# A change to a kernel

A Trainium2 kernel in raw Bass. Each change is traced through the code before it is run; then its result is given, and at the end why.

## The inputs

From the reference program:

~~~python
kernel_name = 'mk_conv_attn_hybrid_d2_conv_nhwc128_8b78d5'
~~~

The reference program's inputs, by name, type and shape:

~~~text
x: float32 [4, 32, 128, 128]
L0_conv_key_w: float32 [1, 16, 16, 9, 2]
L0_conv_key_skip_w: float32 [1, 16]
L0_conv_key_skip_b: float32 [16]
L0_conv_query_w: float32 [1, 16, 16, 9, 2]
L0_conv_query_skip_w: float32 [1, 16]
L0_conv_query_skip_b: float32 [16]
L0_conv_value_w: float32 [1, 16, 16, 9, 2]
L0_conv_value_skip_w: float32 [1, 16]
L0_conv_value_skip_b: float32 [16]
L0_conv_proj_w: float32 [16, 1, 32, 17, 2]
L0_conv_proj_skip_w: float32 [16, 1]
L0_conv_proj_skip_b: float32 [1]
L0_conv_norm1_g: float32 [1]
L0_conv_norm1_b: float32 [1]
L0_conv_attn_norm_g: float32 [1]
L0_conv_attn_norm_b: float32 [1]
L0_conv_norm2_g: float32 [1]
L0_conv_norm2_b: float32 [1]
L0_conv_mixer_w1: float32 [1, 1, 32, 17, 2]
L0_conv_mixer_skip_w1: float32 [1, 1]
L0_conv_mixer_skip_b1: float32 [1]
L0_conv_mixer_norm_g1: float32 [1]
L0_conv_mixer_norm_b1: float32 [1]
L0_conv_mixer_w2: float32 [1, 1, 32, 17, 2]
L0_conv_mixer_skip_w2: float32 [1, 1]
L0_conv_mixer_skip_b2: float32 [1]
L0_conv_mixer_norm_g2: float32 [1]
L0_conv_mixer_norm_b2: float32 [1]
L0_conv_mixer_out_g: float32 [1]
L0_conv_mixer_out_b: float32 [1]
L1_attn_rotation_params: float32 [16384]
L1_attn_entangle_params: float32 [16384]
L1_attn_Wq: float32 [128, 128]
L1_attn_Wk: float32 [128, 128]
L1_attn_Wv: float32 [128, 128]
L1_ffn_router_w: float32 [128, 8]
L1_ffn_router_b: float32 [8]
L1_ffn_expert_w: float32 [8, 128, 128]
L1_ffn_expert_b: float32 [8, 128]
~~~

## The kernel

This version passes the check below. Parts that the changes do not touch are left out, as marked.

~~~python
from contextlib import ExitStack
import numpy as np
import concourse.bass as bass
from concourse import mybir
F32 = mybir.dt.float32
F32R = mybir.dt.float32r
F16 = mybir.dt.float16
ALU = mybir.AluOpType
ACT = mybir.ActivationFunctionType
AX = mybir.AxisListType
P = 128
NB, NT, NH, NW = 4, 32, 128, 128
NI = NB * NT
# ... lines 14 to 17 left out
FM = 2 * K17
ROWS = 2 * K17
NM = ROWS * K17
# ... lines 21 to 23 left out
GRP = 4
# ... lines 25 to 30 left out
D = 128
# ... lines 32 to 35 left out
EXPERTS = 8
# ... lines 37 to 41 left out
def tables():
# ... lines 43 to 52 left out
    low = np.zeros((ROWS, K17))
# ... lines 54 to 56 left out
    low[0, 0] = 1
# ... lines 58 to 75 left out
    parts = [('ident', np.eye(P)), ('tie', on_all(tie)), ('house', house), ('pick', pick), ('dft', dft), ('rows', idft), ('cols', idft * twice),
             ('batch', batch), ('low', lowm.reshape(len(MT), P).T), ('var', on_all(var)),
             ('three', three.reshape(P, 3 * P))]
    at, where = 0, {}
# ... lines 80 to 91 left out
    def step(self, ins):
        ins.then_inc(self.sem, 1)
        self.n += 1
        self.eng.wait_ge(self.sem, self.off + self.n)
    def enter(self, it, per):
        self.before, self.per = self.n, per
# ... lines 98 to 102 left out
def reached(eng, sem, value):
    if not (isinstance(value, int) and value <= 0):
        eng.wait_ge(sem, value)
# ... lines 106 to 108 left out
def semaphores(nc, held, stage, names):
    made = {n: nc.alloc_semaphore(f"{stage}_{n}") for n in names.split()}
    held.extend(made.values())
    return Names(made)
def memory(nc, ctx, where):
    m = Views()
    def sb(scope, name, shape, dtype=F32):
        return scope.enter_context(nc.sbuf_tensor(name, shape, dtype))
# ... lines 117 to 119 left out
    m.ident = keep[:, 0:P]
    m.tie = keep[:, slice(*where['tie'])].rearrange("p (i j) -> p i j", i=EXPERTS)
    m.house = keep[:, slice(*where['house'])]
    m.pick = keep[:, slice(*where['pick'])]
# ... lines 124 to 130 left out
    m.ps = [m.pair[i // 2][:, i % 2 * 512:i % 2 * 512 + 512] for i in range(8)]
    shared = sb(ctx, "row_stats_and_image_stage", [P, 2 * GRP * NW])
    m.st = shared[:, 0:6 * NI].rearrange("p (t s) -> p t s", s=6)
    with ExitStack() as l0:
        m.a = sb(l0, "images_a", [P, NI, NW])
# ... lines 136 to 142 left out
        m.rows, m.cols, m.batch, m.low, m.var = tab('rows', FM), tab('cols', FM), tab('batch'), tab('low'), tab('var')
# ... lines 144 to 156 left out
        m.coefH, m.coefL = (g[0:FM, 2 * NI * FM // 4 * i:2 * NI * FM // 4 * (i + 1)].bitcast(F16)
                            .rearrange("p (t x) -> p t x", t=NI) for i in (0, 1))
        m.modes = sb(l0, "modes", [P, 2, NM])
        r = sb(l0, "transposed", [P, 1920])
        m.turned = r[:, :]
# ... lines 162 to 177 left out
    m.square = m.turned[:, 1920 - FM * FM:]
# ... lines 179 to 193 left out
    with ExitStack() as l1:
        m.fk = sb(l1, "token_factors", [P, 4, NI])
# ... lines 196 to 202 left out
        m.wt = sb(l1, "weights", [P, 2, QW])
# ... lines 204 to 221 left out
        m.rden = sb(l1, "reciprocals", [P, 8])
        m.fs = sb(l1, "scales", [P, 4])
        m.raw = sb(l1, "raw_maps", [P, 5, D])
        m.rawT = sb(l1, "raw_maps_turned", [P, 5, D])
        m.both = sb(l1, "both_maps", [P, 3 * D])
        m.housed = sb(l1, "reflected_maps", [P, 3 * D])
        m.housedT = sb(l1, "reflected_maps_turned", [P, 2 * D])
        m.ones = sb(l1, "ones", [P, P])
        m.dump = sb(l1, "dump", [P, D])
        m.size = sb(l1, "sizes", [P, 12])
        m.root = sb(l1, "roots", [P, 8])
# ... lines 233 to 240 stand in the diff
        m.gate = sb(l2, "gates", [P, NI, EXPERTS])
        m.pb = sb(l2, "scaled", [P, 3, 4, D])
        m.half = sb(l2, "scaled_halves", [P, 2, 2, D])
        m.one = sb(l2, "scaled_sum", [P, 2, D])
        m.u = sb(l2, "residual_and_scaled", [P, 4, D])
        m.y = sb(l2, "group_result", [P, 2, GRP, D])
        m.fac = sb(l2, "row_factors", [P, 4, NI])
        m.g1 = sb(l2, "gate_sums", [P, 2, 8 * GRP])
        m.logit = sb(l2, "logits", [P, 8 * GRP, EXPERTS])
        m.ex = sb(l2, "exponentials", [P, 8 * GRP, EXPERTS])
        m.cnt = sb(l2, "ranks", [P, 8 * GRP, EXPERTS])
        m.win = sb(l2, "wins", [P, 8 * GRP, EXPERTS])
        m.rank = sb(l2, "first_ranks", [P, EXPERTS])[:, :]
    return m
def stage_tokens(nc, held, m, ins, tok, const):
    s = semaphores(nc, held, "tokens", "tables x weights cleared scalars v sums averaged added rooted stored ready split")
# ... lines 257 to 259 left out
    with nc.Block() as block:
# ... lines 261 to 269 left out
        def _(pool):
            pool.memset(m.wraw, 0.0).then_inc(s.cleared, 1)
            pool.memset(m.mixw, 0.0).then_inc(s.cleared, 1)
            pool.memset(m.turned, 0.0)
# ... lines 274 to 276 left out
            pool.tensor_copy(m.colsH, m.cols).then_inc(s.split, 1)
            pool.wait_ge(s.split, 2)
            pool.tensor_tensor(m.rowsL, m.three, m.rowsH, ALU.subtract).then_inc(s.split, 1)
            pool.tensor_tensor(m.colsL, m.cols, m.colsH, ALU.subtract).then_inc(s.split, 1)
            pool.wait_ge(s.split, 4)
        @block.scalar
        def _(act):
# ... lines 284 to 286 left out
            act.wait_ge(s.cleared, 2)
            with nc.allow_non_contiguous_dma(reason="skip weights and biases, a few numbers"):
# ... lines 289 to 293 left out
                for i, n in enumerate(['query', 'key', 'value', 'proj']):
                    w = ins[f'L0_conv_{n}_skip_w'].rearrange("a b -> (a b)")
                    act.dma_start(m.skips[:, 16 * i:16 * i + 16], w.partition_broadcast(P)).then_inc(s.scalars, 16)
                    if n == 'proj':
                        w = ins['L0_conv_proj_w'][:, 0]
                        act.dma_start(m.wraw[48:64, 0:16], w[:, 0:16]).then_inc(s.weights, 16)
                        act.dma_start(m.wraw[48:64, K17 + 1:ROWS], w[:, 31:15:-1]).then_inc(s.weights, 16)
# ... lines 301 to 304 left out
                    act.dma_start(m.wraw[16 * i:16 * i + 16, 0:8, 0:9], w[:, 0:8]).then_inc(s.weights, 16)
                    act.dma_start(m.wraw[16 * i:16 * i + 16, K17 + 1:K17 + 9, 0:9], w[:, 15:7:-1])\
                        .then_inc(s.weights, 16)
                load_mixer(act, m, ins, 1, s.weights)
            act.wait_ge(s.added, 1)
            act.activation(m.spare[:, 320:352], m.spare[:, 320:352], ACT.Sqrt).then_inc(s.rooted, 1)
            act.wait_ge(s.added, 2)
            act.activation(m.col[:, 4:5], m.col[:, 3:4], ACT.Sqrt).then_inc(s.rooted, 1)
            act.wait_ge(s.tables, 48)
            act.wait_ge(s.weights, 16 * 10)
# ... lines 315 to 323 left out
        def _(vec):
            c = Chain(vec, s.v)
            gs = m.spare[:, 0:192].rearrange("p (g k) -> p g k", g=32)
            two, mean, var, rstd, work = (m.spare[:, 192 + 32 * i:224 + 32 * i] for i in (0, 1, 5, 4, 6))
# ... lines 328 to 342 left out
            c.step(vec.tensor_reduce(work, sq, AX.X, ALU.add))
            c.step(vec.tensor_scalar(work, work, 0.5, None, ALU.mult))
            c.step(vec.tensor_tensor(var, gs[:, :, 2], gs[:, :, 5], ALU.add))
            vec.scalar_tensor_tensor(out=var, in0=var, scalar=1.0 / 512, in1=work, op0=ALU.mult, op1=ALU.add)\
# ... lines 347 to 349 left out
            vec.wait_ge(s.rooted, 1)
# ... lines 351 to 369 left out
            vec.wait_ge(s.rooted, 2)
# ... lines 371 to 379 left out
def stage_forward(nc, held, m, tok):
    s = semaphores(nc, held, "forward", "in0 in1 in2 in3 first copied second scaled v")
# ... lines 382 to 385 left out
    with nc.Block() as block:
# ... lines 387 to 397 left out
        def _(pe):
            def body(it):
                for u in range(UN):
# ... lines 401 to 406 left out
                    mm.then_inc(s.first, 1)
# ... lines 408 to 410 left out
            pe.wait_ge(s.copied, NG)
# ... lines 412 to 418 left out
        def _(act):
            with act.Fori(0, NG // UN) as it:
                for u in range(UN):
                    g = it * UN + u
                    act.wait_ge(s.first, g + 1)
                    act.copy(m.half33[:, bass.ds(g * GRP, GRP), :],
                             m.ps[u % 2][:, 0:GRP * FQ].rearrange("p (t x) -> p t x", t=GRP)).then_inc(s.copied, 1)
# ... lines 426 to 442 left out
    c.step(vec.scalar_tensor_tensor(out=im[:, 0:K17], in0=sc, scalar=-1.0, in1=cs, op0=ALU.mult, op1=ALU.subtract))
def stage_modes(nc, held, m):
    s = semaphores(nc, held, "modes", "v modes weights high turned copied gram")
# ... lines 446 to 455 left out
    with nc.Block() as block:
        @block.vector
        def _(vec):
# ... lines 459 to 472 left out
            vec.drain().then_inc(s.weights, 1)
# ... lines 474 to 496 left out
            vec.drain().then_inc(s.high, 1)
# ... lines 498 to 502 left out
        def _(pe):
            for i, bank in enumerate(banks):
                if i == 0:
                    pe.wait_ge(s.weights, 1)
# ... lines 507 to 511 left out
                mm.then_inc(s.turned, 1)
            pe.wait_ge(s.high, 1)
            for r, cs in enumerate(hbanks):
# ... lines 515 to 518 left out
                mm.then_inc(s.turned, 1)
            for k in range(HC):
                pe.wait_ge(s.copied, len(banks) + k // 4 + 1)
# ... lines 522 to 524 left out
        def _(act):
            for i, bank in enumerate(banks):
                act.wait_ge(s.turned, i + 1)
                for j, (_, n, dst, wide, _) in enumerate(bank):
                    ins = act.copy(dst, m.ps[i % NBK][0:n, j * P:j * P + wide])
                ins.then_inc(s.copied, 1)
            for r, cs in enumerate(hbanks):
                i = len(banks) + r
                act.wait_ge(s.turned, i + 1)
                act.copy(m.gramT[:, cs[0]:cs[-1] + 1, :].rearrange("p c t -> p (c t)"),
                         m.ps[i % NBK][:, 0:P * len(cs)]).then_inc(s.copied, 1)
def stage_weights(nc, held, m):
    s = semaphores(nc, held, "weights", "v")
# ... lines 538 to 593 left out
def stage_scores(nc, held, m):
    s = semaphores(nc, held, "scores", "v a p0 p1 p2 p3 used done sub exp cleared probs turned copied mixed mixc")
# ... lines 596 to 598 left out
    with nc.Block() as block:
        def operands(k, j):
            a, part = left[j]
            return over(m.modesT[:, k, part, :], 1, HEADS), over(a[:, k, :], 2, P)
        @block.vector
        def _(vec):
# ... lines 605 to 618 left out
            vec.wait_ge(s.exp, 1)
# ... lines 620 to 622 left out
            vec.wait_ge(s.cleared, 2)
# ... lines 624 to 640 left out
        def _(pool):
# ... lines 642 to 647 left out
            pool.memset(m.probD, 0.0).then_inc(s.cleared, 1)
            pool.memset(m.mixD, 0.0).then_inc(s.cleared, 1)
        @block.scalar
        def _(act):
            for k in range(LOWT):
                if k:
                    act.wait_ge(s.used, 4 * (k - 1) + 4)
                a, part = left[3]
# ... lines 656 to 659 left out
            act.activation(m.expo, m.score, ACT.Exp).then_inc(s.exp, 1)
            for i in range(4):
                act.wait_ge(s.turned, i + 1)
                act.copy(m.probT[:, 4 * i:4 * i + 4, :].rearrange("p h t -> p (h t)"), m.ps[1 + i][:, :])\
                    .then_inc(s.copied, 1)
        @block.tensor
        def _(pe):
# ... lines 667 to 680 left out
            for h in range(HEADS):
                mm = pe.transpose(m.ps[1 + h // 4][:, (h % 4) * P:(h % 4) * P + P], m.probD[:, h, :], m.ident)
                if h % 4 == 3:
                    mm.then_inc(s.turned, 1)
            pe.wait_ge(s.probs, 2)
            pe.transpose(m.ps[5][:, 0:P], m.mixD, m.ident).then_inc(s.mixed, 1)
# ... lines 687 to 689 left out
def stage_mix(nc, held, m, mix):
    s = semaphores(nc, held, "mix", "v mixed added stored xm used summed free reduced turned copied")
# ... lines 692 to 695 left out
    with nc.Block() as block:
        @block.tensor
        def _(pe):
# ... lines 699 to 716 left out
            for k, (m0, n) in enumerate(MT):
# ... lines 718 to 723 left out
                mm.then_inc(s.turned, 1)
        @block.scalar
        def _(act):
            for k, (m0, n) in enumerate(MT):
                act.wait_ge(s.turned, k + 1)
                src = m.ps[k % 3][:, 0:2 * P].rearrange("p (c n) -> p c n", c=2)[:, :, 0:n]
                act.copy(m.modes[:, :, m0:m0 + n], src).then_inc(s.copied, 1)
# ... lines 731 to 737 left out
        def _(vec):
# ... lines 739 to 760 left out
            vec.wait_ge(s.copied, len(MT))
# ... lines 762 to 779 left out
    return vec.scalar_tensor_tensor(out=g[:, 0, :, 1], in0=ip, scalar=-1.0, in1=im_, op0=ALU.mult, op1=ALU.subtract)
# ... lines 781 to 798 left out
def stage_inverse(nc, held, m, kind, mix=None, ins=None):
    s = semaphores(nc, held, "inverse_" + kind, "in0 in1 in2 in3 v sized rooted total scaled turned high low first bhigh "
# ... lines 801 to 811 left out
    def spread(flat, n):
        return flat[:, 0:n * NW].rearrange("p (t w) -> p t w", t=n)
    with nc.Block() as block:
        @block.sync
        def _(sp):
# ... lines 817 to 823 left out
            if kind == 'mix1':
                load_mixer(sp, m, ins, 2, s.weights)
                sp.wait_ge(s.weights, 32)
# ... lines 827 to 834 left out
        def _(pe):
            def first(q):
                if q == 0:
                    pe.wait_ge(s.high, len(COEF_BANKS))
# ... lines 839 to 841 left out
                for i, g in enumerate(range(4 * q, min(4 * q + 4, TRIPLES))):
                    n = min(3, NI - 3 * g)
                    part = m.ps[q % 2][0:n * FM, i * NW:i * NW + NW]
# ... lines 845 to 848 left out
                mm.then_inc(s.first, 1)
            def second(b):
# ... lines 851 to 856 left out
                part = slice(0, len(gs) * NW)
                pe.matmul(out, m.rowsH[:, j, :], m.halfH[:, q % 2, part], start=True, stop=False)
                pe.matmul(out, m.rowsL[:, j, :], m.halfH[:, q % 2, part], start=False, stop=False)
                pe.matmul(out, m.rowsH[:, j, :], m.halfL[:, q % 2, part], start=False, stop=True).then_inc(s.rows, 1)
            def forward(b):
                pe.wait_ge(s.ready, b + 1)
                if b >= 2:
                    pe.wait_ge(s.copied, b - 1)
# ... lines 865 to 871 left out
            for r, xs in enumerate(COEF_BANKS):
                if r >= 6:
                    pe.wait_ge(s.high, r - 5)
# ... lines 875 to 877 left out
                mm.then_inc(s.turned, 1)
# ... lines 879 to 891 left out
        def _(act):
            def half(q):
                act.wait_ge(s.first, q + 1)
# ... lines 895 to 901 left out
            def copied(b):
                act.wait_ge(s.forward, b + 1)
                n = width(b)
                act.copy(images(m.half17, b), m.ps[6 + b % 2][:, 0:n * FM].rearrange("p (t x) -> p t x", t=n))\
                    .then_inc(s.copied, 1)
# ... lines 907 to 934 left out
        def _(vec):
# ... lines 936 to 946 left out
            def linear(b):
# ... lines 948 to 950 left out
                for i in range(len(gs)):
                    img = 12 * q + j + 3 * i
# ... lines 953 to 955 left out
            def statistics(b):
                vec.wait_ge(s.used, b + 1)
                q, j, gs = sets[b]
                for i in range(len(gs)):
                    img = 12 * q + j + 3 * i
# ... lines 961 to 984 left out
            for r, xs in enumerate(COEF_BANKS):
                vec.wait_ge(s.high, r + 1)
                n = len(xs)
                dst, high = (t[:, :, xs[0]:xs[0] + n].rearrange("p t x -> p x t") for t in (m.coefL, m.coefH))
# ... lines 989 to 1006 left out
def stage_factors(nc, held, m, kind):
    s = semaphores(nc, held, "factors_" + kind, "v ones sums summed added rooted")
    half = m.spare[:, 128:2176]
    ones, total, mean, var = m.spare[:, 0:P], half[:, 0:128], half[:, 128:256], half[:, 256:384]
    root, root2, t = half[:, 384:512], half[:, 512:640], half[:, 640:768]
    dev = half[:, 768:1024].rearrange("p (t k) -> p t k", k=2)
    sc1, bi1, sc2, bi2, sa, sb = (m.aff[:, i, :] for i in range(6))
    def scalar(i):
        return m.sc[:, i:i + 1]
    with nc.Block() as block:
# ... lines 1017 to 1028 left out
        def _(vec):
            c = Chain(vec, s.v)
            vec.memset(ones, 1.0).then_inc(s.ones, 1)
# ... lines 1032 to 1048 left out
            vec.wait_ge(s.rooted, 1)
# ... lines 1050 to 1054 left out
            if kind == 'proj':
# ... lines 1056 to 1058 left out
                vec.wait_ge(s.rooted, 2)
# ... lines 1060 to 1065 left out
def stage_attended(nc, held, m):
    s = semaphores(nc, held, "attended", "normed staged first copied")
    with nc.Block() as block:
        @block.vector
        def _(vec):
            def step(t, u):
                if live(t):
                    for j in range(GRP):
                        img = bass.ds(t * GRP + j, 1)
                        e = vec.tensor_scalar(m.b[:, img, :], m.b[:, img, :], m.aff[:, 0, img], m.aff[:, 1, img],
                                              ALU.mult, ALU.add)
                    e.then_inc(s.normed, 1)
                g = t - 2
                if live(g):
                    vec.wait_ge(s.first, g + 1)
                    vec.tensor_copy(m.half17[:, bass.ds(g * GRP, GRP), :],
                                    m.ps[u % 2][:, 0:GRP * FM].rearrange("p (t x) -> p t x", t=GRP))\
                        .then_inc(s.copied, 1)
            sweep(vec, step, 2)
        @block.scalar
        def _(act):
            def step(t, u):
                act.wait_ge(s.normed, t + 1)
                reached(act, s.first, t - 1)
                for j in range(GRP):
                    img = bass.ds(t * GRP + j, 1)
                    e = act.activation(m.ust[:, u % 2, j, :], m.b[:, img, :].rearrange("p a w -> p (a w)"), ACT.Identity,
                                       scale=m.aff[:, 2, img], bias=m.aff[:, 3, img])
                e.then_inc(s.staged, 1)
            sweep(act, step, 0)
        @block.tensor
        def _(pe):
            def step(t, u):
                pe.wait_ge(s.staged, t + 1)
                reached(pe, s.copied, t - 1)
                for j in range(GRP):
                    mm = pe.matmul(m.ps[u % 2][:, j * FM:j * FM + FM], m.ust[:, u % 2, j, :], m.dft17,
                                   start=True, stop=True)
                mm.then_inc(s.first, 1)
            sweep(pe, step, 0)
def stage_mixer(nc, held, m, i):
    s = semaphores(nc, held, f"mixer{i}", "v second added rooted")
    rounds = [(0, 12), (12, 24), (24, 34)]
    zr, zi, t1, t2 = (m.spare[:, NM * k:NM * k + NM] for k in range(4))
    wide = m.spare[:, 4 * NM:4 * NM + FM * FM]
    prod = m.spare[:, 0:FM * FM]
    var, root, fac = (m.col[:, 16 + j:17 + j] for j in range(3))
    with nc.Block() as block:
# ... lines 1114 to 1121 left out
        def _(act):
            act.wait_ge(s.added, 1)
            act.activation(root, var, ACT.Sqrt).then_inc(s.rooted, 1)
        @block.vector
        def _(vec):
# ... lines 1127 to 1146 left out
            vec.wait_ge(s.rooted, 1)
# ... lines 1148 to 1151 left out
def stage_residual(nc, held, m, ins):
    s = semaphores(nc, held, "residual", "in0 in1 in2 in3 normed partly whole")
# ... lines 1154 to 1156 left out
    with nc.Block() as block:
# ... lines 1158 to 1168 left out
        def _(act):
            def step(t, u):
                for j in range(GRP):
                    img = bass.ds(t * GRP + j, 1)
                    a = m.a[:, img, :].rearrange("p a w -> p (a w)")
                    e = act.activation(a, a, ACT.Identity, scale=m.aff[:, 0, img], bias=m.aff[:, 1, img])
                e.then_inc(s.normed, 1)
# ... lines 1176 to 1186 left out
        def _(vec):
            def step(t, u):
                if live(t):
                    reached(vec, s.whole, t)
                    vec.wait_ge(s.normed, t + 1)
                    vec.wait_ge(s.partly, t + 1)
                    vec.tensor_tensor(group(m.b, t), group(m.b, t), group(m.a, t), ALU.add).then_inc(s.whole, 1)
                g = t - 1
                if live(g):
                    if isinstance(g, int) and g == NG - 1:
                        vec.wait_ge(s.whole, NG)
                    for j in range(GRP):
                        img = bass.ds(g * GRP + j, 1)
                        vec.bn_stats(m.st[:, img, :], m.b[:, img, :])
            sweep(vec, step, 1)
def row_factors(vec, c, st, fac, factor, rooted):
# ... lines 1203 to 1209 left out
    c.step(vec.scalar_tensor_tensor(out=dev, in0=q, scalar=1.0 / D, in1=dev, op0=ALU.mult, op1=ALU.add))
    vec.tensor_scalar(dev, dev, EPS, None, ALU.add).then_inc(factor, 1)
    vec.wait_ge(rooted, 1)
    c.step(vec.reciprocal(dev, dev))
def stage_maps(nc, held, m, ins):
    s = semaphores(nc, held, "maps", "v loaded turned turned_copied maps maps_copied housed housed_copied gram squares "
# ... lines 1216 to 1219 left out
    with nc.Block() as block:
        @block.sync
        def _(sp):
            for i, n in enumerate(names):
# ... lines 1224 to 1226 left out
                sp.dma_start(raw[:, i, :], src).then_inc(s.loaded, 16)
        @block.tensor
        def _(pe):
            pe.wait_ge(s.loaded, 80)
            for i in range(5):
                mm = pe.transpose(m.ps[i // 4][:, (i % 4) * D:(i % 4) * D + D], raw[:, i, :], m.ident)
            mm.then_inc(s.turned, 1)
# ... lines 1234 to 1245 left out
            pe.matmul(m.ps[6][:, 0:3], m.ones[:, :], size[:, 0:3], start=True, stop=True).then_inc(s.totals, 1)
        @block.scalar
        def _(act):
            act.wait_ge(s.factor, 1)
            act.activation(m.fk[:, 1], m.fk[:, 1], ACT.Sqrt).then_inc(s.rooted_rows, 1)
            act.wait_ge(s.turned, 1)
# ... lines 1252 to 1255 left out
            act.activation(root[:, 0:2], size[:, 4:6], ACT.Sqrt).then_inc(s.rooted, 1)
        @block.vector
        def _(vec):
# ... lines 1259 to 1268 left out
            vec.wait_ge(s.turned, 1)
# ... lines 1270 to 1278 left out
            for i in range(3):
                part = housed[:, i * D:i * D + D]
# ... lines 1281 to 1288 left out
            vec.wait_ge(s.rooted, 1)
# ... lines 1290 to 1306 left out
QW = 1024
QN = SEQ // QW
# ... lines 1309 to 1312 left out
PERQ = QW // P
# ... lines 1314 to 1324 left out
def tiles(j):
# ... lines 1326 to 1339 left out
def stage_attention(nc, held, m):
    s = semaphores(nc, held, "attn", "scored inner outer high low valued left_a left_b split prepared pool_v turned "
# ... lines 1342 to 1349 left out
        bank, _, freed, n = side(key)
# ... lines 1351 to 1354 left out
        bank, filled, _, n = side(key)
# ... lines 1356 to 1359 left out
    with nc.Block() as block:
        @block.tensor
        def _(pe):
            def scores(t):
# ... lines 1364 to 1369 left out
                if c % QN == 0 and k % PERQ == 0:
                    pe.wait_ge(s.turned, 4 * (c + k // PERQ + 1))
                par, q = c // QN % 2, c % 2
                part = slice(k * P, k * P + P)
# ... lines 1374 to 1378 left out
            def values(t):
                c, k = divmod(t, KT)
                par = c // QN % 2
                pe.wait_ge(s.high, t + 1)
# ... lines 1383 to 1401 left out
            def norm(n, i):
                if i == 0:
                    pe.wait_ge(s.turned, 4 * n + 4)
                bank = begin(pe, ('norm', n, i))
                par = n // QN % 2
                for h in (0, 1):
                    at = n % QN * QW + (2 * i + h) * P
# ... lines 1409 to 1412 left out
            def norms(n):
                pe.wait_ge(s.reduced, 4 * (n + 1))
                bank = begin(pe, ('norms', n))
                pe.transpose(bank[0:PERQ, 0:P], m.sumqk[:, n % 4, 0, :], m.ident).then_inc(full[use['norms', n][0]], 1)
            def query(c, h):
                pe.wait_ge(s.turned, 4 * c + 4)
                bank = begin(pe, ('query', c, h))
                part = slice(c % QN * QW + 512 * h, c % QN * QW + 512 * h + 512)
# ... lines 1421 to 1424 left out
            def result(c, j):
                pe.wait_ge(s.split, 2 * c + 1 + (j > 0))
                bank = begin(pe, ('result', c, j))
                for i, n in enumerate(tiles(j)):
                    part = slice(n * P, n * P + P)
# ... lines 1430 to 1504 left out
        def _(vec):
            def turned(n, low, i):
# ... lines 1507 to 1509 left out
                at = n % QN * QW + 512 * i
                vec.tensor_copy((m.kL if low else m.kH)[:, n // QN % 2, at:at + 512], bank[:, 512 * i:512 * i + 512])\
                    .then_inc(s.turned, 1)
                if i == 1:
                    vec.wait_ge(s.turned, 4 * n + 2 * low + 2)
# ... lines 1515 to 1536 left out
            def query_low(c, h):
                bank = side(('query', c, h))[0]
                q, part = c % 2, slice(512 * h, 512 * h + 512)
# ... lines 1540 to 1556 left out
            def result(c, n):
                j, i = n // 3, n % 3
                bank = side(('result', c, j))[0]
                img = c * PERQ + n
                vec.wait_ge(s.inverse, 6 * c + 2 * j + 2)
                vec.scalar_tensor_tensor(out=m.b[:, img, :], in0=bank[:, 130 * i:130 * i + D], scalar=m.rden[:, i:i + 1],
                                         in1=m.b[:, img, :], op0=ALU.mult, op1=ALU.add).then_inc(s.done, 1)
                if n == tiles(j)[-1]:
                    vec.wait_ge(s.done, img + 1)
                    vec.sem_inc(free[use['result', c, j][0]], 1)
            def statistics(c, n):
                img = c * PERQ + n
                vec.wait_ge(s.done, img + 1)
                vec.bn_stats(m.st[:, img, :], m.b[:, img, :])
            c = Chain(vec, s.vec_v)
            for n in (0, 1):
                cols, img = slice(0, D - 1), slice(8 * n + 4, 8 * n + 8)
# ... lines 1574 to 1580 left out
            for n in (0, 1):
                for low in (0, 1):
                    turned(n, low, 0)
                    turned(n, low, 1)
# ... lines 1585 to 1591 left out
            for t in range(STEPS):
# ... lines 1593 to 1596 left out
                vec.tensor_copy(m.wH[:, t % DEEP, :], m.wt[:, t % 2, :]).then_inc(s.high, 1)
                if k == LEAD - 2 and c:
                    leave(c - 1)
                vec.wait_ge(s.high, t + 1)
# ... lines 1601 to 1606 left out
                for n in range(2, CHUNKS):
                    for low in (0, 1):
                        for i in (0, 1):
                            if t == turn_at(n, low) + LEAD + (i if n > QN else 0):
                                turned(n, low, i)
# ... lines 1612 to 1638 left out
        def _(pool):
# ... lines 1640 to 1645 left out
            def prepare(n, i):
# ... lines 1647 to 1649 left out
                img, tile = n * PERQ + 4 * g, n % QN * PERQ + 4 * g
                cols = slice(0, D - 1)
                x, t = m.b[:, img:img + 4, cols], m.centred[:, g, :, cols]
                high, low = m.vH[:, par, tile:tile + 4, cols], m.vL[:, par, tile:tile + 4, cols]
                if i % 4 == 0:
                    after(pool.tensor_tensor(t, x, over(m.fk[:, 0, img:img + 4], 2, D - 1), ALU.subtract))
                elif i % 4 == 1:
                    after(pool.tensor_tensor(t, t, over(m.fk[:, 1, img:img + 4], 2, D - 1), ALU.mult))
                elif i % 4 == 2:
                    after(pool.tensor_copy(high, t))
                else:
                    pool.tensor_tensor(low, t, high, ALU.subtract).then_inc(s.prepared, 1)
                    pool.wait_ge(s.prepared, 2 * n + g - 1 if n >= 2 else n + 1)
            def split(c, i):
                h, part = i // 2, slice(i // 2 * 512, i // 2 * 512 + 512)
# ... lines 1665 to 1667 left out
                if i % 2 == 0:
                    pool.wait_ge((s.left_a, s.left_b)[h], c + 1)
                    after(pool.tensor_copy(m.oH[:, part], m.oS[:, part]))
                else:
                    pool.tensor_tensor(m.oL[:, part], m.oS[:, part], m.oH[:, part], ALU.subtract).then_inc(s.split, 1)
# ... lines 1673 to 1684 left out
                    if c + QN < CHUNKS and 4 <= k < 12:
                        pool.wait_ge(s.low, c * KT + k + 1)
                        prepare(c + QN, k - 4)
            for i in range(4):
                split(CHUNKS - 1, i)
        @block.sync
        def _(sp):
            for c in range(CHUNKS):
                sp.wait_ge(s.norms, 2 * c + 2)
                if c >= 2:
                    sp.wait_ge(s.scored, KT * (c - 1))
# ... lines 1696 to 1722 stand in the diff
    for n in range(NI + 1):
        order += [(n, 0), (n - 1, 2), (n, 1), (n - 1, 3)]
# ... lines 1725 to 1731 stand in the diff
            with nc.allow_non_contiguous_dma(reason="weights of the experts, once"):
                sp.dma_start(m.w8[:, 0:EXPERTS * D].rearrange("p (e c) -> p e c", e=EXPERTS),
                             ins['L1_ffn_expert_w'].rearrange("e d c -> d e c")).then_inc(s.loaded, 16)
                sp.dma_start(m.w8[:, EXPERTS * D:], ins['L1_ffn_router_w']).then_inc(s.loaded, 16)
                sp.wait_ge(s.cleared, 1)
                sp.dma_start(m.bias[D - 1:D, 0:EXPERTS * D].rearrange("p (e c) -> p e c", e=EXPERTS),
                             ins['L1_ffn_expert_b'].unsqueeze(0)).then_inc(s.biased, 16)
                sp.dma_start(m.bias[D - 1:D, EXPERTS * D:], ins['L1_ffn_router_b'].unsqueeze(0)).then_inc(s.biased, 16)
            for g in range(NG):
                sp.wait_ge(s.result, (g + 1) * GRP)
                sp.dma_start(out_img[:, g * GRP:g * GRP + GRP, :], m.y[:, g % 2]).then_inc(stored[g % 2], 16)
            for u in (0, 1):
                sp.wait_ge(stored[u], NG // 2 * 16)
        @block.tensor
        def _(pe):
            def turn(t):
                pe.wait_ge(s.normed, t + 1)
                reached(pe, s.low, t - 1)
                for j in range(GRP):
                    mm = pe.transpose(m.ps[t % 2][:, j * P:j * P + P], m.ln[:, t % 2, j, :], m.ident)
                mm.then_inc(s.turned, 1)
            def logit(t):
# ... lines 1754 to 1770 stand in the diff
                    if h == 1 and n >= 2:
                        pe.wait_ge(s.scaled, n - 1)
                    cols = slice(512 * h, 512 * h + 512)
                    pe.matmul(bank, m.lnH[:, t % RING, j, :], m.w8H[:, cols], start=True, stop=False)
                    pe.matmul(bank, m.lnH[:, t % RING, j, :], m.w8L[:, cols], start=False, stop=False)
                    pe.matmul(bank, m.lnL[:, t % RING, j, :], m.w8H[:, cols], start=False, stop=True)\
                        .then_inc((s.tile_d, s.tile_a)[h], 1)
            pe.wait_ge(s.loaded, 32)
            for i in range(2):
                pe.matmul(m.pair[1][:, 512 * i:512 * i + 512], m.house, m.w8[:, 512 * i:512 * i + 512], start=True, stop=True)
            pe.matmul(m.pair[2][:, 0:EXPERTS], m.house, m.w8[:, EXPERTS * D:], start=True, stop=True).then_inc(s.weights, 1)
            for t in range(BATCHES[0]):
                turn(t)
                if t >= 1:
                    logit(t - 1)
# ... lines 1786 to 1806 stand in the diff
                    act.wait_ge(s.tile_a, (t - RING + 1) * GRP)
                act.copy(m.lnH[:, t % RING], banked(m, t % 2)).then_inc(s.high, 1)
            def exps_of(k):
                act.wait_ge(s.shifted, k + 1)
                part = m.ex[:, 0:BATCHES[k] * GRP, :]
                act.activation(part, part, ACT.Exp).then_inc(s.exp, 1)
            def scaled(n):
                act.wait_ge(s.tile_a, n + 1)
                act.wait_ge(s.gates, batch_of[n // GRP] + 1)
                if n >= 3:
                    act.wait_ge(s.halved, n - 2)
                for e in range(4):
                    o = act.activation(m.pb[:, n % 3, e, :], m.ps[ABANK[n % 2]][:, e * D:e * D + D], ACT.Copy,
                                       scale=m.gate[:, n, 4 + e:5 + e])
                o.then_inc(s.scaled, 1)
            act.wait_ge(s.factor, 1)
# ... lines 1823 to 1839 stand in the diff
        def _(vec):
            c = Chain(vec, s.v)
            def low(t):
                vec.wait_ge(s.high, t + 1)
                vec.tensor_tensor(m.lnL[:, t % RING], banked(m, t % 2), m.lnH[:, t % RING], ALU.subtract).then_inc(s.low, 1)
            def algebra(k):
                n = BATCHES[k] * GRP
# ... lines 1847 to 1853 stand in the diff
                for d in range(1, EXPERTS):
                    ahead, later = slice(0, EXPERTS - d), slice(d, EXPERTS)
# ... lines 1856 to 1864 stand in the diff
                c.step(vec.reciprocal(total, total))
                vec.tensor_tensor(gate, gate, over(total, 2, EXPERTS), ALU.mult).then_inc(s.gates, 1)
                yield
            def add(n, e):
                if not 0 <= n < NI:
                    return
                if e == 0:
                    vec.wait_ge(s.tile_d, n + 1)
                    vec.wait_ge(s.gates, batch_of[n // GRP] + 1)
                    if n >= 4:
# ... lines 1875 to 1882 left out
            row_factors(vec, c, m.st, m.fac, s.factor, s.rooted)
            c.step(vec.tensor_tensor(m.fac[:, 2], m.b[:, :, D - 1], m.fac[:, 0], ALU.subtract))
            c.step(vec.scalar_tensor_tensor(out=m.fac[:, 0], in0=m.fac[:, 2], scalar=-TILT, in1=m.fac[:, 0],
                                            op0=ALU.mult, op1=ALU.add))
            vec.scalar_tensor_tensor(out=m.fac[:, 2], in0=m.fac[:, 0], scalar=-1.0, in1=m.fac[:, 1],
                                     op0=ALU.mult, op1=ALU.mult).then_inc(s.factor, 1)
            for e in range(EXPERTS):
                o = vec.memset(m.rank[:, e:e + 1], float(EXPERTS - 1 - e))
            c.step(o)
            vec.wait_ge(s.weights, 1)
# ... lines 1893 to 1900 stand in the diff
                pass
# ... lines 1902 to 1909 stand in the diff
                        work = None
                add(n, 0)
# ... lines 1912 to 1918 stand in the diff
            pool.memset(m.bias, 0.0).then_inc(s.cleared, 1)
            pool.memset(m.ln[:, :, :, D - 1:D], 1.0).then_inc(s.ones, 1)
            for n in range(NI + 2):
                if n < NI:
                    pool.wait_ge(s.scaled, n + 1)
                    if n >= 2:
                        pool.wait_ge(s.paired, n - 1)
                    pool.tensor_tensor(m.half[:, n % 2], m.pb[:, n % 3, 0:2], m.pb[:, n % 3, 2:4], ALU.add).then_inc(s.halved, 1)
                if 0 <= n - 1 < NI:
                    v = n - 1
# ... lines 1929 to 1932 left out
                if 0 <= n - 2 < NI:
# ... lines 1934 to 1940 left out
def build(nc, ins, const, where, out, upto=99):
    with ExitStack() as ctx:
        tok = nc.dram_tensor("tokens_scratch", (NI, NH, NW), F32, kind="Internal").ap()
        mix = nc.dram_tensor("mixed_scratch", (NI, NH, NW), F32, kind="Internal").ap()
        m = memory(nc, ctx, where)
        held = []
# ... lines 1947 to 1994 left out
~~~

## The check

Each version is built for the chip and then run in the instruction-level simulator with its race detector on. The run must end, and the outputs must be finite and agree with the reference within bounds. A version can fail by a data race, a semaphore race, a deadlock, NaN or inf, wrong values, a read of memory that it has not written, or a refusal by the build. The simulator fills memory that was never written with NaN and refuses most reads of bytes that still belong to an earlier tile.

## Change 1, to the kernel above

~~~diff
--- before.py
+++ after.py
@@ -233,8 +233,8 @@
     with ExitStack() as l2:
         m.w8 = sb(l2, "expert_weights", [P, EXPERTS * D + EXPERTS])[:, :]
         m.bias = sb(l2, "expert_biases", [P, EXPERTS * D + EXPERTS])[:, :]
-        m.w8H = sb(l2, "expert_weights_high", [P, EXPERTS * D + EXPERTS], F32R)[:, :]
-        m.w8L = sb(l2, "expert_weights_low", [P, EXPERTS * D + EXPERTS], F32R)[:, :]
+        m.w8H = sb(l2, "expert_weights_high", [P, EXPERTS * D + 2 * EXPERTS], F32R)[:, :]
+        m.w8L = sb(l2, "expert_weights_low", [P, EXPERTS * D], F32R)[:, :]
         m.ln = sb(l2, "normed", [P, 2, GRP, D])
         m.lnH = sb(l2, "normed_high", [P, RING, GRP, P], F32R)
         m.lnL = sb(l2, "normed_low", [P, RING, GRP, P], F32R)
@@ -1696,27 +1696,28 @@
                 for src, dst in ((m.rowH, m.qH), (m.rowL, m.qL)):
                     sp.dma_start(dst[D - 1:D, c % 2, :].rearrange("p (i t) -> p i t", i=PERQ), src[:, c % 4, :])\
                         .then_inc(row[c % 2], 16)
-BATCHES = [4, 8, 8, 8, 4]
+BATCHES = [3, 5, 8, 8, 8]
 RING = 16
-SETTLE = 11
+DELAY = 5
 def batch_plan():
     first = [sum(BATCHES[:k]) for k in range(len(BATCHES))]
     prep, pieces, exps = {}, {}, {}
     for k in range(1, len(BATCHES)):
         at, slots = first[k - 1] * GRP, BATCHES[k - 1] * GRP
+        parts = min(7, slots // 4)
+        spread = slots - 1 - parts - DELAY - 1
         for i in range(BATCHES[k]):
-            prep.setdefault(at + i * (slots - SETTLE) // BATCHES[k], []).append(first[k] + i)
-        for i in range(7):
-            pieces[at + slots - 8 + i] = k
-        exps[at + slots - 6] = k
+            prep.setdefault(at + i * spread // BATCHES[k], []).append(first[k] + i)
+        for i in range(parts):
+            pieces[at + slots - 1 - parts + i] = (k, parts)
+        exps[at + slots - parts] = k
     return first, prep, pieces, exps
 def stage_ffn(nc, held, m, ins, out):
-    s = semaphores(nc, held, "ffn", "loaded cleared biased v factor rooted weights ones normed turned high low logits shifted exp gates "
+    s = semaphores(nc, held, "ffn", "loaded cleared biased v factor rooted weights ones normed turned high low logits shifted exp copied gates "
                    "tile_d tile_a chain scaled halved paired result stored0 stored1")
     out_img = out.rearrange("b t h w -> h (b t) w")
     stored = [s.stored0, s.stored1]
     first, prep, pieces, exps = batch_plan()
-    LAST = NI + 2
     batch_of = [k for k, n in enumerate(BATCHES) for _ in range(n)]
     DBANK, ABANK = [2, 3, 7], [4, 5]
     order = []
@@ -1725,7 +1726,7 @@
     order = [(n, e) for n, e in order if 0 <= n < NI]
     place = {key: i for i, key in enumerate(order)}
     def logits(k):
-        return m.ps[6][:, k % 2 * 256:k % 2 * 256 + BATCHES[k] * GRP * EXPERTS].rearrange("p (t e) -> p t e", e=EXPERTS)
+        return m.ps[6][:, 0:BATCHES[k] * GRP * 2 * EXPERTS].rearrange("p (t c e) -> p t c e", c=2, e=EXPERTS)
     with nc.Block() as block:
         @block.sync
         def _(sp):
@@ -1754,17 +1755,20 @@
                 k = batch_of[t]
                 pe.wait_ge(s.low, t + 1)
                 pe.wait_ge(s.weights, 2)
-                reached(pe, s.gates, k - 1)
+                if t == first[k]:
+                    reached(pe, s.copied, k)
                 for j in range(GRP):
-                    at = k % 2 * 256 + ((t - first[k]) * GRP + j) * EXPERTS
-                    part, cols = m.ps[6][:, at:at + EXPERTS], slice(EXPERTS * D, EXPERTS * D + EXPERTS)
+                    at = ((t - first[k]) * GRP + j) * 2 * EXPERTS
+                    part, cols = m.ps[6][:, at:at + 2 * EXPERTS], slice(EXPERTS * D, EXPERTS * D + 2 * EXPERTS)
                     pe.matmul(part, m.lnH[:, t % RING, j, :], m.w8H[:, cols], start=True, stop=False)
-                    pe.matmul(part, m.lnH[:, t % RING, j, :], m.w8L[:, cols], start=False, stop=False)
-                    mm = pe.matmul(part, m.lnL[:, t % RING, j, :], m.w8H[:, cols], start=False, stop=True)
+                    mm = pe.matmul(part[:, 0:EXPERTS], m.lnL[:, t % RING, j, :], m.w8H[:, cols][:, 0:EXPERTS],
+                                   start=False, stop=True)
                 mm.then_inc(s.logits, 1)
             def expert(n):
                 t, j = divmod(n, GRP)
                 pe.wait_ge(s.low, t + 1)
+                if n == 0:
+                    pe.wait_ge(s.weights, 3)
                 for h, bank in ((0, m.ps[DBANK[n % 3]]), (1, m.ps[ABANK[n % 2]])):
                     if h == 0 and n >= 3:
                         pe.wait_ge(s.chain, place[n - 3, 3] + 1)
@@ -1786,21 +1790,22 @@
             logit(BATCHES[0] - 1)
             for n in range(NI):
                 expert(n)
+                for t in prep.get(n - DELAY, []):
+                    logit(t)
                 for t in prep.get(n - 2, []):
-                    logit(t)
-                for t in prep.get(n, []):
                     turn(t)
         @block.scalar
         def _(act):
-            def normed(t):
+            def normed(t, tiles):
                 reached(act, s.turned, t - 1)
                 if t < 2:
                     act.wait_ge(s.ones, 1)
-                for j in range(GRP):
+                for j in tiles:
                     img = t * GRP + j
                     e = act.activation(m.ln[:, t % 2, j, 0:D - 1], m.b[:, img, 0:D - 1], ACT.Identity,
                                        scale=m.fac[:, 1, img:img + 1], bias=m.fac[:, 2, img:img + 1])
-                e.then_inc(s.normed, 1)
+                if tiles[-1] == GRP - 1:
+                    e.then_inc(s.normed, 1)
             def high(t):
                 act.wait_ge(s.turned, t + 1)
                 if t >= RING:
@@ -1823,17 +1828,19 @@
             act.activation(m.fac[:, 1], m.fac[:, 1], ACT.Sqrt).then_inc(s.rooted, 1)
             act.wait_ge(s.factor, 2)
             for t in range(BATCHES[0]):
-                normed(t)
+                normed(t, range(GRP))
                 if t >= 1:
                     high(t - 1)
             high(BATCHES[0] - 1)
             exps_of(0)
             for n in range(NI):
-                for t in prep.get(n, []):
-                    normed(t)
                 scaled(n)
                 for t in prep.get(n - 1, []):
+                    normed(t, (2, 3))
+                for t in prep.get(n - 2, []):
                     high(t)
+                for t in prep.get(n, []):
+                    normed(t, (0, 1))
                 if n in exps:
                     exps_of(exps[n])
         @block.vector
@@ -1847,7 +1854,10 @@
                 logit, ex, cnt, win = (x[:, 0:n, :] for x in (m.logit, m.ex, m.cnt, m.win))
                 gate, top, total = m.gate[:, first[k] * GRP:first[k] * GRP + n, :], m.g1[:, 0, 0:n], m.g1[:, 1, 0:n]
                 vec.wait_ge(s.logits, first[k] + BATCHES[k])
-                c.step(vec.tensor_copy(logit, logits(k)))
+                wide = logits(k)
+                c.step(vec.tensor_copy(logit, wide[:, :, 0]))
+                vec.tensor_tensor(logit, wide[:, :, 1], logit, ALU.add).then_inc(s.copied, 1)
+                vec.wait_ge(s.copied, k + 1)
                 c.step(vec.tensor_reduce(top, logit, AX.X, ALU.max))
                 vec.tensor_tensor(ex, logit, over(top, 2, EXPERTS), ALU.subtract).then_inc(s.shifted, 1)
                 c.step(vec.tensor_copy(cnt, over(m.rank, 1, n)))
@@ -1856,9 +1866,7 @@
                     c.step(vec.tensor_tensor(win[:, :, ahead], logit[:, :, ahead], logit[:, :, later], ALU.is_ge))
                     c.step(vec.tensor_tensor(cnt[:, :, ahead], cnt[:, :, ahead], win[:, :, ahead], ALU.subtract))
                     c.step(vec.tensor_tensor(cnt[:, :, later], cnt[:, :, later], win[:, :, ahead], ALU.add))
-                    if d < 6:
-                        yield
-                yield
+                    yield
                 vec.wait_ge(s.exp, k + 1)
                 c.step(vec.scalar_tensor_tensor(out=gate, in0=cnt, scalar=1.5, in1=ex, op0=ALU.is_lt, op1=ALU.mult))
                 c.step(vec.tensor_reduce(total, gate, AX.X, ALU.add))
@@ -1893,8 +1901,10 @@
             vec.wait_ge(s.biased, 32)
             c.step(vec.tensor_tensor(m.w8[:, 0:EXPERTS * D], m.pair[1], m.bias[:, 0:EXPERTS * D], ALU.add))
             c.step(vec.tensor_tensor(m.w8[:, EXPERTS * D:], m.pair[2][:, 0:EXPERTS], m.bias[:, EXPERTS * D:], ALU.add))
-            c.step(vec.tensor_copy(m.w8H, m.w8))
-            vec.tensor_tensor(m.w8L, m.w8, m.w8H, ALU.subtract).then_inc(s.weights, 1)
+            c.step(vec.tensor_copy(m.w8H[:, 0:EXPERTS * D + EXPERTS], m.w8))
+            vec.tensor_tensor(m.w8H[:, EXPERTS * D + EXPERTS:], m.w8[:, EXPERTS * D:],
+                              m.w8H[:, EXPERTS * D:EXPERTS * D + EXPERTS], ALU.subtract).then_inc(s.weights, 1)
+            vec.tensor_tensor(m.w8L, m.w8[:, 0:EXPERTS * D], m.w8H[:, 0:EXPERTS * D], ALU.subtract).then_inc(s.weights, 1)
             for t in range(BATCHES[0]):
                 low(t)
             for _ in algebra(0):
@@ -1902,8 +1912,10 @@
             work = None
             for n in range(NI + 1):
                 if n in pieces:
-                    work = work or algebra(pieces[n])
-                    next(work, None)
+                    k, parts = pieces[n]
+                    work = work or algebra(k)
+                    for _ in range(-(-8 // parts)):
+                        next(work, None)
                     if n + 1 not in pieces:
                         for _ in work:
                             pass
@@ -1912,7 +1924,7 @@
                 add(n - 1, 2)
                 add(n, 1)
                 add(n - 1, 3)
-                for t in prep.get(n - 1, []):
+                for t in prep.get(n - 3, []):
                     low(t)
         @block.gpsimd
         def _(pool):
~~~

### Trace

1. The hunks in diff order.
 - Memory: `m.w8H` goes from 1032 to 1040 columns (F32R), and `m.w8L` from 1032 to 1024.
 - Plan: `BATCHES = [3, 5, 8, 8, 8]`, `DELAY = 5` replaces `SETTLE`, and `prep`, `pieces`, `exps` get new formulas.
 - Semaphores: `copied` is added; `LAST` goes.
 - `logits(k)`: bank 6 is viewed as (t, c=2, e), with no halves by batch parity.
 - PE `logit`: waits `s.copied` at the first tile of a batch and issues two matmuls, 16 and 8 columns wide. `expert(0)` waits `s.weights` 3. `logit` runs at lag 5, `turn` at lag 2.
 - ACT `normed(t, tiles)`: split into (0,1) and (2,3), with the increment only on the second half. `high` runs at lag 2.
 - DVE `algebra`: copy, add, `s.copied`, one yield per d.
 - DVE weights: the low router part goes in w8H's last 8 columns; two increments of `s.weights`.
 - DVE loop: several `next` calls per slot; `low` at lag 3.

2. Space. w8H gains 8 × 4 = 32 bytes per partition and w8L loses 32, so the sum is unchanged. Closed.

3. Reads of the new w8H columns. Columns 0:1032 come from `tensor_copy(m.w8H[:, 0:EXPERTS * D + EXPERTS], m.w8)`, and 1032:1040 from `m.w8[:, 1024:]` minus `m.w8H[:, 1024:1032]`. The copy sits in `c.step`, so the subtraction sees it complete. `logit` reads 1024:1040 after `pe.wait_ge(s.weights, 2)`: one increment from PE's own router matmul, the second from the router subtraction. DVE waits for weights 1 first, so the order is fixed. `m.w8L` columns 0:1024 are read in `expert`, and `if n == 0: pe.wait_ge(s.weights, 3)` covers them. No reader of w8L's old router columns is printed. Closed.

4. Bank 6. The largest batch has 8 × 4 × 16 = 512 fp32, exactly 2 KiB, one bank. Each tile's pair of matmuls is a complete group: start=True over 16 columns, then an add into the first 8. Does the next group's start destroy an earlier one? The Trainium skill's PSUM page says `first_mm` clears bits over the bank and not data, and earlier groups are finished, so nothing is lost. The second 8 columns never receive the stop=True matmul, but that page says `last_mm` has no observable effect on hardware. The values are lnH·wH + lnL·wH in c=0 and lnH·wL in c=1, which DVE adds. That is the same three products. Closed.

5. Reuse of bank 6. The first tile of batch k waits copied ≥ k, and algebra(k-1) raises copied to k with the add that reads PSUM last. For k=0, `reached` skips the wait. The add takes one PSUM and one SBUF input, which is legal for VectorE. Closed.

6. The plan by hand. `first` = [0, 3, 8, 16, 24].
 - k=1: at=0, slots=3·4=12, parts=min(7,3)=3, spread=12−1−3−5−1=2. The term `i * spread // BATCHES[k]` is i·2//5 for i=0..4: 0, 0, 0, 1, 1. So prep[0]=[3,4,5] and prep[1]=[6,7]. pieces are 8, 9, 10; exps[9]=1.
 - k=2: at=12, slots=20, parts=5, spread=8. prep[12..19] hold t=8..15, one each; pieces 26..30; exps[27].
 - k=3: at=32, slots=32, parts=7, spread=18. prep at 32, 34, 36, 38, 41, 43, 45, 47; pieces 56..62; exps[57].
 - k=4: the same, shifted to 64; pieces 88..94; exps[89].
 Three tiles share slot 0 for k=1, while `m.ln` has two slots (t % 2).

7. Generator count. algebra yields 7 times in the d loop and once at the end, 8 in all. parts=3 gives 3 calls × 3 = 9; `next(work, None)` tolerates the extra one. parts=5 gives 2 × 5 = 10 and parts=7 gives 2 × 7 = 14, also tolerated. Closed.

8. Prologue counts. ACT runs `normed(t, range(GRP))` for t=0, 1, 2, each with `tiles[-1] == 3`, so normed=3. PE runs turn(0), turn(1), turn(2): turned=3. `high` and `low` follow to 3, then logits to 3, and batch 0's gates can complete after exps_of(0).

9. ACT at n=0. `scaled(0)` waits tile_a ≥ 1 (PE's expert(0)) and gates ≥ 1, both attainable. prep.get(-1) and prep.get(-2) are empty. Then `for t in prep.get(n, []): normed(t, (0, 1))` runs with [3, 4, 5].
 - t=3: `reached(act, s.turned, t - 1)` waits turned ≥ 2, which holds. Halves 0 and 1 go into slot 1; tiles[-1]=1, so there is no increment.
 - t=4: turned ≥ 3, which holds. Slot 0, no increment.
 - t=5: turned ≥ 4. Only three turns have been done. Can the fourth happen?

10. The fourth increment of turned is turn(3). Its first line is `pe.wait_ge(s.normed, t + 1)`, normed ≥ 4. The normed semaphore stands at 3. Its next increment is `if tiles[-1] == GRP - 1: e.then_inc(s.normed, 1)`, first reached by `normed(3, (2, 3))`, which ACT issues from `prep.get(n - 1)` at n=1. That comes after normed(5, (0, 1)) of n=0 in ACT's program. A wait stops ACT's stream, so the n=1 call is never reached.

11. Could anything else raise either count? `s.turned` is raised only by `mm.then_inc(s.turned, 1)` in `turn`, and `s.normed` only in ACT's `normed`. `reached` skips a wait only for an integer ≤ 0, and the value here is 4. PE runs expert(0), expert(1) and expert(2) (the last needs scaled ≥ 1, which ACT has given), then from `prep.get(n - 2)` at n=2 calls turn(3) and stands at normed ≥ 4. The cycle is ACT waits turned ≥ 4 → PE turn(3) waits normed ≥ 4 → ACT's later instruction.

12. Did the old form have this cycle? It issued all four tiles of normed(t) with the increment before the next t, so turned could advance. The split, together with three tiles in one slot, closes the cycle. For k=2, one tile per slot: at n=13 ACT issues normed(8,(2,3)) and then normed(9,(0,1)). That part would run; only k=1 is fatal.

13. Is there an earlier failure? ACT's writes of ln for t=3 and t=4 are guarded by turned ≥ 2 and ≥ 3, so turns 1 and 2 have finished reading those slots. The column of ones is guarded by `s.ones`. Nothing before n=0 shows a race or an unwritten read.

14. Weighing: the w8H layout, bank 6 and the `copied` and `weights` counts hold. The ACT–PE cycle at t=5 depends on no timing and is met in the first slot of the main loop. The forecast is a hang in the ffn stage, with ACT waiting on turned ≥ 4 and PE on normed ≥ 4.

Verdict before the run: it deadlocks (chance of passing: 2 in 100).

### Result

The version deadlocked.

~~~text
DeadlockException: Deadlock detected!
simulate(): machine quiescent with 9 timeline(s) still parked — deadlock:
  Core 0: PE waits for ACT, ACT waits for PE.
  The program has branches, so an instruction said to be still to come may never run.
  Core 0: PE is stuck at I-23672 (EventSemaphore, just before kernel.py:1752): ffn_normed (Sem227) is 3 and must be >= 4. ACT I-25315 (Activation, kernel.py:1805) would add 1, but comes 8 instructions after I-25305, where ACT is stuck; 28 more instructions would add to it.
  Core 0: ACT is stuck at I-25305 (Activation, kernel.py:1805): ffn_turned (Sem228) is 3 and must be >= 4. PE I-23676 (Matmult, kernel.py:1752) would add 1, but comes 4 instructions after I-23672, where PE is stuck; 28 more instructions would add to it.
  Core 0: DVE is stuck at I-26573 (EventSemaphore, just before kernel.py:1888): ffn_tile_d (Sem236) is 3 and must be >= 4. PE I-23693 (Matmult, kernel.py:1780) would add 1, but comes 18 instructions after I-23672, where PE is stuck; 124 more instructions would add to it.
  Core 0: SP is stuck at I-23531 (DMACopy, kernel.py:1743): ffn_result (Sem242) is 0 and must be >= 4. PL I-28140 (TensorTensor, kernel.py:1952) would add 1, but comes 6 instructions after I-28130, where PL is stuck; 127 more instructions would add to it.
  Core 0: PL is stuck at I-28130 (
~~~

## Trying a fix

Steps 9 to 11 found it: ACT's I-25305, `normed(5, (0, 1))`, needs `ffn_turned` 4, while PE's I-23672, `turn(3)`, needs `ffn_normed` 4. Because `spread` is 2 for five tiles, slots are shared; batch sizes with `spread` at least `BATCHES[k]` give each tile its own.

~~~diff
--- before.py
+++ after.py
@@ -1697,5 +1697,5 @@
                     sp.dma_start(dst[D - 1:D, c % 2, :].rearrange("p (i t) -> p i t", i=PERQ), src[:, c % 4, :])\
                         .then_inc(row[c % 2], 16)
-BATCHES = [3, 5, 8, 8, 8]
+BATCHES = [4, 5, 8, 8, 7]
 RING = 16
 DELAY = 5
~~~

The sum stays 32 and `spread` becomes 5, 8, 18, 18 for 5, 8, 8, 7 tiles, so no slot holds two. `normed(t, (2, 3))` then precedes `normed(t + 1, (0, 1))`, and `turn(t)` finds `low(t - 2)` already issued. Batch 1's last logit falls at slot 9, its algebra at 11. The largest batch still fills bank 6 exactly. The remaining risk is the two-width logit group, which the hang kept mostly unrun. Chance of passing: 85 in 100.

The patched version passed the check.

The pass confirms that the deadlock is gone and that the two-width logit group holds; the patched version was not run on a chip. The patch cures the fault: it adds no wait and keeps the split of `normed`. It gives up the change's first batch of three tiles and last of eight for four and seven. `batch_plan` still does not test `spread` against `BATCHES[k]`, so other sizes could bring the cycle back.

## Why change 1 failed

A tile that reuses a slot of `m.ln` must not be started before the increment that lets that slot be read again can be issued. `normed` and its wait `t - 1` on two slots set the rule. Before the change each tile raised normed before the next began, so two tiles in one loop slot were harmless.

There was a second cycle behind the first, by the code. The failing plan put turn(3), turn(4) and turn(5) into PE's slot 2. There `reached(pe, s.low, t - 1)` asks for low ≥ 4 at t = 5. DVE issues `low(3)` only after `add(3, 0)`, which needs `expert(3)`, a later PE instruction. One tile per slot removes this cycle too.

A chip would hang too: by the code the two waits cannot be met in any timing, and the Trainium skill's page on debugging hangs lists unsatisfiable semaphore waits as a cause.

The trace in hindsight. The forecast was right, and for the real cause; steps 9 and 10 decided it. Recounted, the plan of step 6 holds. The trace did not look at turn(5)'s wait for low ≥ 4, a second cycle between PE and DVE that the failing run did not reach. That run stopped near the start of the ffn main loop, so it does not itself test step 12's view that only k=1 is fatal. The patched version keeps the weight, bank 6 and `copied` code of steps 3 to 5, and its pass bears those steps out as far as the simulator goes.

To carry over. When a producer's work on a tile is split so that the increment moves to a later loop slot, list all tiles started before that increment and check that none of their buffer-reuse waits needs a consumer step that itself waits on the deferred increment.
